# A small GpSimd add at the head of every chunk in the gather passes, with its own SBUF tile

A Trainium2 kernel in raw Bass, reviewed for correctness before it was run.

## The reference

~~~python
import numpy as np
import jax
import jax.numpy as jnp
def _softmax(x, axis=-1):
    return jax.nn.softmax(x, axis=axis)
def _gelu(x):
    return jax.nn.gelu(x, approximate=True)
def _silu(x):
    return jax.nn.silu(x)
def _sigmoid(x):
    return jax.nn.sigmoid(x)
def _layernorm(x, axis=-1, eps=1e-05):
    m = jnp.mean(x, axis=axis, keepdims=True)
    v = jnp.var(x, axis=axis, keepdims=True)
    return (x - m) / jnp.sqrt(v + eps)
def _scatter_add(tgt, idx, src, axis=0):
    return tgt.at[idx].add(src)
def _segment_sum(src, seg, n):
    return jax.ops.segment_sum(src, seg, n)
kernel_name = 'mk_gnn_resnorm_d4_gnn_r32_dc1c43'
def setup_inputs(seed: int=0):
    np.random.seed(seed)
    _w = jnp.asarray
    def _rec_inputs():
        import jax
        import jax.numpy as jnp
        _gk = jax.random.key(seed)
        x = -0.0009044 + 1 * jax.random.normal(jax.random.fold_in(_gk, 1), (3125, 32), jnp.float32)
        _s = jax.random.randint(jax.random.fold_in(_gk, 2), (25000,), 0, 3125, jnp.int32)
        _d = jax.random.randint(jax.random.fold_in(_gk, 3), (25000,), 0, 3125, jnp.int32)
        _loop = jnp.arange(3125, dtype=jnp.int32)
        src = jnp.concatenate([_s, _d, _loop])
        dst = jnp.concatenate([_d, _s, _loop])
        _o = jnp.argsort(dst, stable=True)
        src = src[_o]
        dst = dst[_o]
        edge_attr_2 = -5.09086e-05 + 0.577461 * jax.random.normal(jax.random.fold_in(_gk, 12), (53125, 2), jnp.float32)
        return (x, src, dst, edge_attr_2)
    x, src, dst, edge_attr_2 = _rec_inputs()
    def _L0_gnn_setup():
        import jax, jax.numpy as jnp
        import numpy as np
        N_NODES = 50000
        N_EDGES = 25000
        IN_FEATS = 32
        OUT_FEATS = 32
        NUM_HEADS = 4
        key = jax.random.key(seed)
        ks = jax.random.split(key, 12)
        H, F, IN = (NUM_HEADS, OUT_FEATS, IN_FEATS)
        h = jax.random.normal(ks[0], (N_NODES, IN), dtype=jnp.float32)
        src = jax.random.randint(ks[1], (N_EDGES,), 0, N_NODES, dtype=jnp.int64)
        dst = jax.random.randint(ks[2], (N_EDGES,), 0, N_NODES, dtype=jnp.int64)
        s = 0.1
        W_gat = jax.random.normal(ks[3], (IN, H * F), dtype=jnp.float32) * s
        attn_l = jax.random.normal(ks[4], (H, F), dtype=jnp.float32) * s
        attn_r = jax.random.normal(ks[5], (H, F), dtype=jnp.float32) * s
        W_ih = jax.random.normal(ks[6], (3 * F, H * F), dtype=jnp.float32) * s
        W_hh = jax.random.normal(ks[7], (3 * F, F), dtype=jnp.float32) * s
        b_ih = jax.random.normal(ks[8], (3 * F,), dtype=jnp.float32) * s
        b_hh = jax.random.normal(ks[9], (3 * F,), dtype=jnp.float32) * s
        return {'h': h, 'W_gat': W_gat, 'attn_l': attn_l, 'attn_r': attn_r, 'W_ih': W_ih, 'W_hh': W_hh, 'b_ih': b_ih, 'b_hh': b_hh, 'src': src, 'dst': dst}
    _L0_gnn_all = _L0_gnn_setup()
    _L0_gnn_in = {k: v for k, v in _L0_gnn_all.items() if k in ('W_gat', 'attn_l', 'attn_r', 'W_ih', 'W_hh', 'b_ih', 'b_hh')}
    del _L0_gnn_all
    def _L1_gnn_setup():
        import jax, jax.numpy as jnp
        import numpy as np
        N_NODES = 3125
        N_EDGES = 50000
        D = 32
        K = 3
        NEG_SLOPE = 0.2
        key = jax.random.key(seed)
        ks = jax.random.split(key, 10)
        s = 1.0 / np.sqrt(D)
        return {'u': jax.random.normal(ks[0], (N_NODES, D), jnp.float32), 'lambda_max': jnp.full((1,), 2.0, jnp.float32), 'edge_src': jax.random.randint(ks[1], (N_EDGES,), 0, N_NODES, jnp.int32), 'edge_dst': jax.random.randint(ks[2], (N_EDGES,), 0, N_NODES, jnp.int32), 'cheb_W': jax.random.normal(ks[3], (K * D, D), jnp.float32) * s, 'cheb_b': jnp.zeros((D,), jnp.float32), 'src_W': jax.random.normal(ks[4], (D, D), jnp.float32) * s, 'src_b': jnp.zeros((D,), jnp.float32), 'dst_W': jax.random.normal(ks[5], (D, D), jnp.float32) * s, 'dst_b': jnp.zeros((D,), jnp.float32), 'attn': jax.random.normal(ks[6], (1, D), jnp.float32) * s}
    _L1_gnn_all = _L1_gnn_setup()
    _L1_gnn_in = {k: v for k, v in _L1_gnn_all.items() if k in ('lambda_max', 'cheb_W', 'cheb_b', 'src_W', 'src_b', 'dst_W', 'dst_b', 'attn')}
    del _L1_gnn_all
    def _L2_gnn_setup():
        import jax, jax.numpy as jnp
        import numpy as np
        N_NODES = 50000
        N_EDGES = 50000
        F_IN = 32
        F_OUT = 32
        BASIS = (4, 4)
        def _tent_basis(u, n):
            centers = jnp.linspace(-1.0, 1.0, n, dtype=u.dtype)
            h = 2.0 / (n - 1)
            return jnp.maximum(0.0, 1.0 - jnp.abs(u[:, None] - centers[None, :]) / h)
        key = jax.random.key(seed)
        k1, k2, k3, k4, k5 = jax.random.split(key, 5)
        x = jax.random.normal(k1, (N_NODES, F_IN), dtype=jnp.float32)
        edge_attr = jax.random.uniform(k2, (N_EDGES, 2), dtype=jnp.float32, minval=-1.0, maxval=1.0)
        weight = jax.random.uniform(k3, (*BASIS, F_IN, F_OUT), dtype=jnp.float32, minval=-0.05, maxval=0.05)
        src = jax.random.randint(k4, (N_EDGES,), 0, N_NODES)
        tgt = jax.random.randint(k5, (N_EDGES,), 0, N_NODES)
        edge_index = jnp.stack([tgt, src], axis=0).astype(jnp.int64)
        return {'x': x, 'edge_attr': edge_attr, 'weight': weight, 'edge_index': edge_index}
    _L2_gnn_all = _L2_gnn_setup()
    _L2_gnn_in = {k: v for k, v in _L2_gnn_all.items() if k in ('weight',)}
    del _L2_gnn_all
    def _L3_gnn_setup():
        import jax, jax.numpy as jnp
        import numpy as np
        EPS = 1e-12
        def _agnn_conv(x, edge_index, beta):
            N = x.shape[0]
            loops = jnp.arange(N, dtype=edge_index.dtype)
            src = jnp.concatenate([edge_index[0], loops])
            dst = jnp.concatenate([edge_index[1], loops])
            norm = jnp.sqrt(jnp.sum(x * x, axis=-1, keepdims=True))
            x_norm = x / jnp.maximum(norm, EPS)
            alpha = beta[0] * jnp.sum(x_norm[dst] * x_norm[src], axis=-1)
            amax = jax.ops.segment_max(alpha, dst, num_segments=N)
            ex = jnp.exp(alpha - amax[dst])
            denom = jax.ops.segment_sum(ex, dst, num_segments=N)
            w = ex / jnp.maximum(denom[dst], EPS)
            out = jax.ops.segment_sum(w[:, None] * x[src], dst, num_segments=N)
            return out
        key = jax.random.key(seed)
        k1, k2 = jax.random.split(key)
        N, D, E = (50000, 32, 50000)
        x = jax.random.normal(k1, (N, D), dtype=jnp.float32)
        edge_index = jax.random.randint(k2, (2, E), 0, N, dtype=jnp.int64)
        beta = jnp.ones((1,), dtype=jnp.float32)
        return {'x': x, 'edge_index': edge_index, 'beta': beta}
    _L3_gnn_all = _L3_gnn_setup()
    _L3_gnn_in = {k: v for k, v in _L3_gnn_all.items() if k in ('beta',)}
    del _L3_gnn_all
    return {'x': x, 'src': src, 'dst': dst, 'edge_attr_2': edge_attr_2, 'L0_gnn_W_gat': _L0_gnn_in['W_gat'], 'L0_gnn_attn_l': _L0_gnn_in['attn_l'], 'L0_gnn_attn_r': _L0_gnn_in['attn_r'], 'L0_gnn_W_ih': _L0_gnn_in['W_ih'], 'L0_gnn_W_hh': _L0_gnn_in['W_hh'], 'L0_gnn_b_ih': _L0_gnn_in['b_ih'], 'L0_gnn_b_hh': _L0_gnn_in['b_hh'], 'L1_gnn_lambda_max': _L1_gnn_in['lambda_max'], 'L1_gnn_cheb_W': _L1_gnn_in['cheb_W'], 'L1_gnn_cheb_b': _L1_gnn_in['cheb_b'], 'L1_gnn_src_W': _L1_gnn_in['src_W'], 'L1_gnn_src_b': _L1_gnn_in['src_b'], 'L1_gnn_dst_W': _L1_gnn_in['dst_W'], 'L1_gnn_dst_b': _L1_gnn_in['dst_b'], 'L1_gnn_attn': _L1_gnn_in['attn'], 'L2_gnn_weight': _L2_gnn_in['weight'], 'L3_gnn_beta': _L3_gnn_in['beta']}
def reference(x, src, dst, edge_attr_2, L0_gnn_W_gat, L0_gnn_attn_l, L0_gnn_attn_r, L0_gnn_W_ih, L0_gnn_W_hh, L0_gnn_b_ih, L0_gnn_b_hh, L1_gnn_lambda_max, L1_gnn_cheb_W, L1_gnn_cheb_b, L1_gnn_src_W, L1_gnn_src_b, L1_gnn_dst_W, L1_gnn_dst_b, L1_gnn_attn, L2_gnn_weight, L3_gnn_beta):
    import jax
    import jax.numpy as jnp
    def _L0_gnn_ref(h, W_gat, attn_l, attn_r, W_ih, W_hh, b_ih, b_hh, src, dst):
        import jax, jax.numpy as jnp
        import numpy as np
        N_NODES = 50000
        N_EDGES = 25000
        IN_FEATS = 32
        OUT_FEATS = 32
        NUM_HEADS = 4
        N = h.shape[0]
        H, F = attn_l.shape
        feat = (h @ W_gat).reshape(N, H, F)
        el = jnp.einsum('nhf,hf->nh', feat, attn_l)
        er = jnp.einsum('nhf,hf->nh', feat, attn_r)
        e = jax.nn.leaky_relu(el[src] + er[dst], 0.2)
        emax = jax.ops.segment_max(e, dst, num_segments=N)
        ee = jnp.exp(e - emax[dst])
        denom = jax.ops.segment_sum(ee, dst, num_segments=N)
        alpha = ee / denom[dst]
        msg = feat[src] * alpha[:, :, None]
        agg = jax.ops.segment_sum(msg, dst, num_segments=N)
        x = agg.reshape(N, H * F)
        gi = x @ W_ih.T + b_ih
        gh = h @ W_hh.T + b_hh
        i_r, i_z, i_n = jnp.split(gi, 3, axis=1)
        h_r, h_z, h_n = jnp.split(gh, 3, axis=1)
        r = jax.nn.sigmoid(i_r + h_r)
        z = jax.nn.sigmoid(i_z + h_z)
        n = jnp.tanh(i_n + r * h_n)
        h_new = (1.0 - z) * n + z * h
        return jax.nn.elu(h_new)
    def _L1_gnn_ref(u, lambda_max, edge_src, edge_dst, cheb_W, cheb_b, src_W, src_b, dst_W, dst_b, attn):
        import jax, jax.numpy as jnp
        import numpy as np
        N_NODES = 3125
        N_EDGES = 50000
        D = 32
        K = 3
        NEG_SLOPE = 0.2
        N = u.shape[0]
        deg = jnp.zeros((N,), u.dtype).at[edge_dst].add(1.0)
        Dinv = jnp.clip(deg, 1.0, None) ** (-0.5)
        def unnL(x):
            m = (x * Dinv[:, None])[edge_src]
            agg = jax.ops.segment_sum(m, edge_dst, num_segments=N)
            return agg * Dinv[:, None]
        re_norm = 2.0 / lambda_max
        X0 = u
        Xt = [X0]
        X1 = X0
        if K > 1:
            h = unnL(X0)
            X1 = -re_norm * h + X0 * (re_norm - 1.0)
            Xt.append(X1)
        for _ in range(2, K):
            h = unnL(X1)
            Xi = -2.0 * re_norm * h + X1 * (2.0 * (re_norm - 1.0)) - X0
            Xt.append(Xi)
            X0, X1 = (X1, Xi)
        Xcat = jnp.concatenate(Xt, axis=1)
        hc = jax.nn.relu(Xcat @ cheb_W + cheb_b)
        H = attn.shape[0]
        fsrc = (hc @ src_W + src_b).reshape(N, H, -1)
        fdst = (hc @ dst_W + dst_b).reshape(N, H, -1)
        e = jax.nn.leaky_relu(fsrc[edge_src] + fdst[edge_dst], NEG_SLOPE)
        logits = jnp.einsum('ehd,hd->eh', e, attn)
        mx = jax.ops.segment_max(logits, edge_dst, num_segments=N)
        mx = jnp.where(jnp.isfinite(mx), mx, 0.0)
        ex = jnp.exp(logits - mx[edge_dst])
        den = jax.ops.segment_sum(ex, edge_dst, num_segments=N)
        a = ex / jnp.where(den > 0, den, 1.0)[edge_dst]
        msg = fsrc[edge_src] * a[:, :, None]
        out = jax.ops.segment_sum(msg, edge_dst, num_segments=N)
        return out.squeeze(1)
    def _L2_gnn_ref(x, edge_attr, weight, edge_index):
        import jax, jax.numpy as jnp
        import numpy as np
        N_NODES = 50000
        N_EDGES = 50000
        F_IN = 32
        F_OUT = 32
        BASIS = (4, 4)
        def _tent_basis(u, n):
            centers = jnp.linspace(-1.0, 1.0, n, dtype=u.dtype)
            h = 2.0 / (n - 1)
            return jnp.maximum(0.0, 1.0 - jnp.abs(u[:, None] - centers[None, :]) / h)
        k1, k2, f_in, f_out = weight.shape
        n_nodes = x.shape[0]
        bu = _tent_basis(edge_attr[:, 0], k1)
        bv = _tent_basis(edge_attr[:, 1], k2)
        basis = (bu[:, :, None] * bv[:, None, :]).reshape(-1, k1 * k2)
        xj = x[edge_index[1]]
        w2 = weight.reshape(k1 * k2, f_in, f_out)
        msg = basis[:, 0:1] * (xj @ w2[0])
        for k in range(1, k1 * k2):
            msg = msg + basis[:, k:k + 1] * (xj @ w2[k])
        out = jax.ops.segment_sum(msg, edge_index[0], num_segments=n_nodes)
        return out
    def _L3_gnn_ref(x, edge_index, beta):
        import jax, jax.numpy as jnp
        import numpy as np
        EPS = 1e-12
        def _agnn_conv(x, edge_index, beta):
            N = x.shape[0]
            loops = jnp.arange(N, dtype=edge_index.dtype)
            src = jnp.concatenate([edge_index[0], loops])
            dst = jnp.concatenate([edge_index[1], loops])
            norm = jnp.sqrt(jnp.sum(x * x, axis=-1, keepdims=True))
            x_norm = x / jnp.maximum(norm, EPS)
            alpha = beta[0] * jnp.sum(x_norm[dst] * x_norm[src], axis=-1)
            amax = jax.ops.segment_max(alpha, dst, num_segments=N)
            ex = jnp.exp(alpha - amax[dst])
            denom = jax.ops.segment_sum(ex, dst, num_segments=N)
            w = ex / jnp.maximum(denom[dst], EPS)
            out = jax.ops.segment_sum(w[:, None] * x[src], dst, num_segments=N)
            return out
        return x + jax.nn.relu(_agnn_conv(x, edge_index, beta))
    edge_index = jnp.stack([src, dst])
    x = _layernorm(x + _L0_gnn_ref(x, L0_gnn_W_gat, L0_gnn_attn_l, L0_gnn_attn_r, L0_gnn_W_ih, L0_gnn_W_hh, L0_gnn_b_ih, L0_gnn_b_hh, src, dst), axis=-1)
    x = _layernorm(x + _L1_gnn_ref(x, L1_gnn_lambda_max, src, dst, L1_gnn_cheb_W, L1_gnn_cheb_b, L1_gnn_src_W, L1_gnn_src_b, L1_gnn_dst_W, L1_gnn_dst_b, L1_gnn_attn), axis=-1)
    x = _layernorm(x + _L2_gnn_ref(x, edge_attr_2, L2_gnn_weight, edge_index), axis=-1)
    x = _layernorm(x + _L3_gnn_ref(x, edge_index, L3_gnn_beta), axis=-1)
    return x
_drawn_inputs = setup_inputs
def setup_inputs(seed=0):
    import zlib
    import numpy as np
    out = dict(_drawn_inputs(seed))
    spreads = {'L1_gnn_cheb_b': (0.0, 0.1), 'L1_gnn_src_b': (0.0, 0.1), 'L1_gnn_dst_b': (0.0, 0.8)}
    factors = {'L0_gnn_attn_l': 3.702, 'L0_gnn_attn_r': 8.0, 'L0_gnn_b_hh': 3.199}
    for name, (base, spread) in spreads.items():
        noise = np.random.default_rng([zlib.crc32(name.encode()), seed]).standard_normal(out[name].shape)
        drawn = base * np.exp(spread * noise) if base else spread * noise
        out[name] = jnp.asarray(drawn.astype(out[name].dtype))
    for name, factor in factors.items():
        out[name] = (out[name] * factor).astype(out[name].dtype)
    return out
~~~

## The kernel before

This version passed the check below.

Parts that the change does not touch are left out, as marked.

~~~python
from contextlib import ExitStack
import concourse.bass as bass
from concourse import mybir
F32 = mybir.dt.float32
I32 = mybir.dt.int32
BF16 = mybir.dt.bfloat16
F16 = mybir.dt.float16
ALU = mybir.AluOpType
ACT = mybir.ActivationFunctionType
X_AXIS = mybir.AxisListType.X
BIG = 1.0e30
TINY = 1.0e-30
SKIP = 1.0e6
LN_EPS = 1.0e-5
NORM_EPS = 1.0e-12
class Count:
    def __init__(self, n=0):
        self.n = n
        self.reg = None
        self.per = 0
    def up(self, k=1):
        self.n += k
        return self.at()
    def at(self, ahead=0):
        if self.reg is None:
            return self.n + ahead
        return self.reg * self.per + (self.n + ahead)
    def enter(self, reg, per):
        self.reg, self.per, self.first = reg, per, self.n
    def leave(self, turns):
        assert self.n - self.first == self.per, (self.n - self.first, self.per)
        self.n = self.first + self.per * turns
        self.reg = None
def gnn_kernel(nc, x, src, dst, edge_attr, W_gat, attn_l, attn_r, W_ih, W_hh, b_ih, b_hh,
               lambda_max, cheb_W, cheb_b, src_W, src_b, dst_W, dst_b, attn, weight, beta, out):
    N, D = x.shape
    E = src.shape[0]
    H = attn_l.shape[0]
    P = 128
    NP = 125
    J = N // NP
    T = E // NP
    L = 25
    CH = T // L
    TURNS = (CH - 3) // 2
    HG = D + 1
    C0 = H * HG + H
    C1 = HG + 1
    W0 = D + 2 * H
    KV, KU = weight.shape[1], weight.shape[0]
    K2 = KU * KV
    assert K2 * D == 512 and KU == KV == 4 and L == J and H * D == P
    assert N == NP * J and E == NP * T and T == CH * L and CH == 2 * TURNS + 3
    GT = 4
    GROUPS = [range(g, min(g + GT, J)) for g in range(0, J, GT)]
    MID = N // 2
    assert MID <= 2048
    BANK = 512
    SLOT = 16
    with ExitStack() as ctx:
        def sb(name, shape, dt=F32):
            return ctx.enter_context(nc.sbuf_tensor(name, shape, dt))
        def sem(name):
            return ctx.enter_context(nc.semaphore(name))
        def dram(name, shape, dt=F32):
            return nc.dram_tensor(name, shape, dt, kind="Internal").ap()
        tab0_dram = dram("tab0_dram", (N, W0))
        tab_cheb_dram = [dram("tab_cheb0_dram", (N, D)), dram("tab_cheb1_dram", (N, D))]
        tab_fsrc_dram = dram("tab_fsrc_dram", (N, D))
        tab_fdst_dram = dram("tab_fdst_dram", (N, D))
        tab_x2_dram = dram("tab_x2_dram", (N, D))
        tab_x3_dram = dram("tab_x3_dram", (N, HG))
        tab_xn_dram = dram("tab_xn_dram", (N, D))
        starts4_dram = dram("starts4_dram", (P * T, H))
        starts32_dram = dram("starts32_dram", (P * T, D))
        scan0_dram = dram("scan0_dram", (P * T, C0))
        scan1_dram = dram("scan1_dram", (P * T, C1))
        scanD_dram = dram("scanD_dram", (P * T, D))
        dst_i = sb("dst_i", [NP, T], I32)
        same = sb("same", [NP, T])
        ident = sb("ident", [P, P])
        ones = sb("ones", [P, P])
        before_qp = sb("before_qp", [P, P])
        before_pq = sb("before_pq", [P, P])
        shift = sb("shift", [P, P])
        carry_qp = sb("carry_qp", [NP, NP])
        carry_pq = sb("carry_pq", [NP, NP])
        no_carry_pq = sb("no_carry_pq", [NP, NP])
        ends = sb("ends", [NP, 4])
        node_i = sb("node_i", [P, J], I32)
        node_f = sb("node_f", [NP, J])
        base_i = sb("base_i", [P, 1], I32)
        base_f = sb("base_f", [NP, 1])
        row_of = sb("row_of", [P, J], I32)
        first_i = sb("first_i", [P, 1], I32)
        end_i = sb("end_i", [P, J], I32)
        start_i = sb("start_i", [P, J], I32)
        mend_get_i = sb("mend_get_i", [P, 1], I32)
        mend_put_i = sb("mend_put_i", [P, 1], I32)
        nodew = sb("nodew", [NP, 13, J])
        idx = sb("idx", [P, 2, L], I32)
        rows = sb("rows", [P, 2, L * W0])
        scan = sb("scan", [P, 2, L * C0])
        edges_d = sb("edges_d", [P, T * D])
        samec = sb("samec", [NP, 2, L])
        brk = sb("brk", [NP, L])
        mrun = sb("mrun", [NP, 2, H, L + 1])
        logit = sb("logit", [NP, H, L])
        rw = sb("rw", [NP, 2, 2, H, L])
        prod = sb("prod", [NP, L, D])
        local = sb("local", [P, C0])
        mended = sb("mended", [P, C0])
        diag = sb("diag", [NP, H, NP])
        cross = sb("cross", [NP, H * NP + H])
        crossT = sb("crossT", [NP, H, NP])
        small = sb("small", [NP, 4, H])
        X = sb("X", [NP, J, D])
        agg = sb("agg", [P, J, C0])
        aggn = sb("aggn", [NP, J, P])
        bigT = sb("bigT", [P, J * NP])
        smallT = sb("smallT", [D + 1, J * NP])
        tab = sb("tab", [P, J, W0])
        scat = sb("scat", [P, J, D])
        work = sb("work", [NP, J, D])
        work2 = sb("work2", [NP, J, D])
        rden = sb("rden", [NP, J, H])
        first_row = sb("first_row", [P, W0])
        attr = sb("attr", [NP, T, 2])
        src_i = sb("src_i", [NP, T], I32)
        src_f = sb("src_f", [NP, T])
        srcc = sb("srcc", [NP, 2, L])
        nodes16 = sb("nodes16", [NP, N], F16)
        stack3 = sb("stack3", [3 * D, D])
        tent = sb("tent", [NP, 2, L, KU])
        basis = sb("basis", [NP, L, KU, KV])
        w_gat = sb("w_gat", [D, P])
        att_lr = sb("att_lr", [D, 2, P])
        w_lr = sb("w_lr", [D, 2 * H])
        w_ih = sb("w_ih", [3 * D, P])
        w_hh = sb("w_hh", [3 * D, D])
        w_ihT = sb("w_ihT", [P, 3 * D])
        w_gatBD = sb("w_gatBD", [P, P])
        w_agg = sb("w_agg", [P, P])
        w_x = sb("w_x", [D + 1, P])
        b_row = sb("b_row", [D + 1, 6 * D])
        w_cheb = sb("w_cheb", [3 * D + 1, D])
        w_sd = sb("w_sd", [D + 1, 2 * D])
        att1 = sb("att1", [NP, D])
        w_spl = sb("w_spl", [P, KU, D])
        scal = sb("scal", [NP, 8])
        ps = ctx.enter_context(nc.psum_tensor("ps", [P, 8, 512], F32))
        consts_made = sem("consts_made")
        scan_cleared = sem("scan_cleared")
        graph_loaded = sem("graph_loaded")
        x_loaded = sem("x_loaded")
        weights_loaded = sem("weights_loaded")
        starts_cleared = sem("starts_cleared")
        vec_done = sem("vec_done")
        vec_for_pe = sem("vec_for_pe")
        pe_for_vec = sem("pe_for_vec")
        group_in_psum = sem("group_in_psum")
        group_copied = sem("group_copied")
        vec_for_act = sem("vec_for_act")
        act_for_vec = sem("act_for_vec")
        vec_for_sync = sem("vec_for_sync")
        vec_for_pool = sem("vec_for_pool")
        table_stored = sem("table_stored")
        dst_rows_in = sem("dst_rows_in")
        scattered = sem("scattered")
        first_in = sem("first_in")
        edges_in = sem("edges_in")
        local_in = sem("local_in")
        agg_in = sem("agg_in")
        idx_in = [sem("idx_in0"), sem("idx_in1")]
        rows_in = [sem("rows_in0"), sem("rows_in1")]
        rows_used = sem("rows_used")
        chunk_scanned = sem("chunk_scanned")
        scan_stored = [sem("scan_stored0"), sem("scan_stored1")]
        edges_filled = sem("edges_filled")
        rows_in_psum = sem("rows_in_psum")
        bx_ready = sem("bx_ready")
        bx_in_psum = sem("bx_in_psum")
        bx_turned = sem("bx_turned")
        msg_in_psum = sem("msg_in_psum")
        msg_moved = sem("msg_moved")
        parts_ready = sem("parts_ready")
        onehot_ready = sem("onehot_ready")
        onehot_used = sem("onehot_used")
        out_stored = sem("out_stored")
        src_grid = src.rearrange("(p t) -> p t", t=T)
        dst_grid = dst.rearrange("(p t) -> p t", t=T)
        def nodes(a):
            return a.rearrange("(p j) c -> p (j c)", j=J)
        PASSES = {
            "gat": (tab0_dram, W0, scan0_dram, C0, H),
            "cheb0": (tab_cheb_dram[0], D, scanD_dram, D, 0),
            "cheb1": (tab_cheb_dram[1], D, scanD_dram, D, 0),
            "gatv2": (tab_fsrc_dram, D, scan1_dram, C1, 1),
            "agnn": (tab_x3_dram, HG, scan1_dram, C1, 1),
        }
        ORDER = list(PASSES)
        def chunks(eng, counts, step):
            before = [c.n for c, per in counts]
            step(0, 0, 0)
            step(1, 1, L)
            counts = [(c, c.n - n if per is None else per) for (c, per), n in zip(counts, before)]
            with eng.Fori(0, TURNS) as turn:
                for c, per in counts:
                    c.enter(turn, per)
                step(2, 0, turn * (2 * L) + 2 * L)
                step(3, 1, turn * (2 * L) + 3 * L)
            for c, per in counts:
                c.leave(TURNS)
            step(CH - 1, 0, (CH - 1) * L)
        bx = aggn[:, :, :].rearrange("p j c -> p (j c)")[:, 0:2 * K2 * D].rearrange("p (s c) -> p s c", s=2)
        bxT = rows[:, 0, 0:2 * KU * NP].rearrange("p (s c) -> p s c", s=2)
        parts = agg[0:NP, :, :].rearrange("p j c -> p (j c)").bitcast(BF16)[:, 0:2 * L * 3 * D]\
            .rearrange("p (b t c) -> p b t c", b=2, t=L)
        def onehot(s):
            return scan[0:NP, s, :].bitcast(BF16)[:, 0:N]
        with nc.Block() as block:
            @block.sync
            def _(sp):
                vec_sync, scanned = Count(), Count()
                gathered = [Count(), Count()]
                sp.dma_start(dst_i[:, :], dst_grid).then_inc(graph_loaded, SLOT)
                sp.dma_start(src_i[:, :], src_grid).then_inc(weights_loaded, SLOT)
                sp.dma_start(X[:, :, :].rearrange("p j c -> p (j c)"), nodes(x)).then_inc(x_loaded, SLOT)
                for t, a in [
                    (w_gat[:, :], W_gat),
                    (att_lr[:, 0, :], attn_l.rearrange("h f -> (h f)").partition_broadcast(D)),
                    (att_lr[:, 1, :], attn_r.rearrange("h f -> (h f)").partition_broadcast(D)),
                    (w_ih[:, :], W_ih),
                    (w_hh[:, :], W_hh),
                    (b_row[D:D + 1, 0:3 * D], b_ih.rearrange("(a n) -> a n", a=1)),
                    (b_row[D:D + 1, 3 * D:6 * D], b_hh.rearrange("(a n) -> a n", a=1)),
                    (w_cheb[0:3 * D, :], cheb_W),
                    (w_cheb[3 * D:3 * D + 1, :], cheb_b.rearrange("(a n) -> a n", a=1)),
                    (w_sd[0:D, 0:D], src_W),
                    (w_sd[0:D, D:2 * D], dst_W),
                    (w_sd[D:D + 1, 0:D], src_b.rearrange("(a n) -> a n", a=1)),
                    (w_sd[D:D + 1, D:2 * D], dst_b.rearrange("(a n) -> a n", a=1)),
                    (att1[:, :], attn.rearrange("h f -> (h f)").partition_broadcast(NP)),
                    (scal[:, 0:1], lambda_max.partition_broadcast(NP)),
                    (scal[:, 1:2], beta.partition_broadcast(NP)),
                    (attr[:, :, :].rearrange("p t c -> p (t c)"), edge_attr.rearrange("(p t) c -> p (t c)", t=T)),
                ]:
                    sp.dma_start(t, a).then_inc(weights_loaded, SLOT)
                for u in range(KU):
                    sp.dma_start(w_spl[:, u, :], weight[u].rearrange("v f o -> (v f) o"))\
                        .then_inc(weights_loaded, SLOT)
                sp.wait_ge(scan_cleared, 1)
                sp.dma_start(starts4_dram.rearrange("(p t) c -> p (t c)", t=T), scan[:, 0, 0:T * H])\
                    .then_inc(starts_cleared, SLOT)
                whole = scan[:, :, :].rearrange("p b c -> p (b c)")
                flat = starts32_dram.rearrange("(p t) c -> p (t c)", t=T)
                for a in range(0, T * D, 2 * L * C0):
                    sp.dma_start(flat[:, a:a + 2 * L * C0], whole).then_inc(starts_cleared, SLOT)
                def store_table(a, t):
                    sp.wait_ge(vec_for_sync, vec_sync.up())
                    sp.dma_start(nodes(a), t).then_inc(table_stored, SLOT)
                def load_edges(a, width, lots):
                    sp.wait_ge(scattered, lots * SLOT)
                    sp.dma_start(edges_d[:, 0:T * width], a.rearrange("(p t) c -> p (t c)", t=T))\
                        .then_inc(edges_in, SLOT)
                def run_pass(name):
                    table, width, scan_dram, C, heads = PASSES[name]
                    grid = scan_dram.rearrange("(p t) c -> p (t c)", t=T)
                    def step(k, b, t0):
                        if gathered[b].n or k >= 2:
                            sp.wait_ge(rows_in[b], gathered[b].at())
                        sp.dma_start(idx[0:NP, b, :], src_grid[:, bass.ds(t0, L)]).then_inc(idx_in[b], SLOT)
                        gathered[b].up(SLOT * L)
                        if k >= 2:
                            store(b, t0 - 2 * L)
                    def store(b, t0):
                        sp.wait_ge(chunk_scanned, scanned.up())
                        sp.dma_start(grid[:, bass.ds(t0 * C, L * C)], scan[:, b, 0:L * C])\
                            .then_inc(scan_stored[b], SLOT)
                    chunks(sp, [(gathered[0], SLOT * L), (gathered[1], SLOT * L), (scanned, 2)], step)
                    store(1, (CH - 2) * L)
                    store(0, (CH - 1) * L)
                tabf = tab[:, :, :].rearrange("p j c -> p (j c)")
                scatf = scat[:, :, :].rearrange("p j c -> p (j c)")
                store_table(tab0_dram, tabf[0:NP, :])
                load_edges(starts4_dram, H, J)
                run_pass("gat")
                store_table(tab_cheb_dram[0], tabf[0:NP, 0:J * D])
                run_pass("cheb0")
                store_table(tab_cheb_dram[1], tabf[0:NP, 0:J * D])
                run_pass("cheb1")
                store_table(tab_fsrc_dram, tabf[0:NP, 0:J * D])
                store_table(tab_fdst_dram, scatf[0:NP, :])
                load_edges(starts32_dram, D, 2 * J + 3)
                run_pass("gatv2")
                store_table(tab_x2_dram, scatf[0:NP, :])
                load_edges(starts32_dram, D, 3 * J + 4)
                store_table(tab_x3_dram, tabf[0:NP, 0:J * HG])
                store_table(tab_xn_dram, scatf[0:NP, :])
                load_edges(starts32_dram, D, 4 * J + 4)
                run_pass("agnn")
                sp.wait_ge(vec_for_sync, vec_sync.up())
                sp.dma_start(nodes(out), X[:, :, :].rearrange("p j c -> p (j c)")).then_inc(out_stored, SLOT)
                sp.wait_ge(out_stored, SLOT)
                for b in range(2):
                    sp.wait_ge(scan_stored[b], len(ORDER) * SLOT * ((CH + 1 - b) // 2))
                sp.wait_ge(table_stored, 8 * SLOT)
                sp.wait_ge(scattered, (4 * J + len(ORDER)) * SLOT)
            @block.gpsimd
            def _(pool):
                vec_pool, used = Count(), Count()
                loaded = [Count(), Count()]
                put = Count()
                stored = [Count(), Count()]
                tables = Count()
                pool.memset(ones[:, :], 1.0).then_inc(consts_made, 1)
                pool.memset(row_of[:, :], 0).then_inc(consts_made, 1)
                pool.memset(first_i[:, :], 0).then_inc(consts_made, 1)
                pool.memset(end_i[:, :], 0).then_inc(consts_made, 1)
                pool.memset(start_i[:, :], int(SKIP)).then_inc(consts_made, 1)
                pool.memset(mend_get_i[:, :], 0).then_inc(consts_made, 1)
                pool.memset(mend_put_i[:, :], int(SKIP)).then_inc(consts_made, 1)
                pool.memset(idx[:, :, :], 0).then_inc(consts_made, 1)
                pool.iota(node_i[:, :], [[1, J]], base=0, channel_multiplier=J).then_inc(consts_made, 1)
                pool.iota(base_i[:, :], [[1, 1]], base=0, channel_multiplier=T).then_inc(consts_made, 1)
                pool.iota(nodes16[:, :], [[1, N]], base=-MID, channel_multiplier=0,
                          allow_small_or_imprecise_dtypes=True).then_inc(consts_made, 1)
                pool.wait_ge(consts_made, 11)
                for t, op, base, cm, st in [
                    (ident, ALU.is_equal, 0, 1, -1),
                    (before_qp, ALU.is_gt, 0, -1, 1),
                    (before_pq, ALU.is_gt, 0, 1, -1),
                    (shift, ALU.is_equal, 1, 1, -1),
                ]:
                    pool.affine_select(t[:, :], ones[:, :], [[st, P]], op, 0.0, base=base,
                                       channel_multiplier=cm).then_inc(consts_made, 1)
                def gather(o, table, index, s):
                    pool.indirect_dma_start(o, None, table, bass.IndirectOffsetOnAxis(index, 0)).then_inc(s, SLOT)
                def scatter(table, index, rows_, last):
                    pool.indirect_dma_start(table, bass.IndirectOffsetOnAxis(index, 0), rows_, None,
                                            bounds_check=last, oob_is_err=False).then_inc(scattered, SLOT)
                    put.up(SLOT)
                def scatter_starts(a, c):
                    for j in range(J):
                        scatter(a, start_i[:, j:j + 1], scat[:, j, 0:c], E - 1)
                def run_pass(name):
                    table, width, scan_dram, C, heads = PASSES[name]
                    n = ORDER.index(name)
                    if heads:
                        free, count = rows_used, used
                    else:
                        free, count = chunk_scanned, Count(n * CH)
                    def step(k, b, t0):
                        pool.wait_ge(idx_in[b], loaded[b].up(SLOT))
                        if k >= 2:
                            pool.wait_ge(free, count.up())
                        for t in range(L):
                            gather(rows[:, b, t * width:(t + 1) * width], table, idx[:, b, t:t + 1], rows_in[b])
                    chunks(pool, [(loaded[0], SLOT), (loaded[1], SLOT), (count, 2)], step)
                    count.up(2)
                    for b in range(2):
                        pool.wait_ge(scan_stored[b], stored[b].up(SLOT * ((CH + 1 - b) // 2)))
                    gather(local[:, 0:C], scan_dram, mend_get_i[:, 0:1], local_in)
                    pool.wait_ge(vec_for_pool, vec_pool.up())
                    scatter(scan_dram, mend_put_i[:, 0:1], mended[:, 0:C], E - 1)
                    pool.wait_ge(scattered, put.at())
                    for j in range(J):
                        gather(agg[:, j, 0:C], scan_dram, end_i[:, j:j + 1], agg_in)
                pool.wait_ge(vec_for_pool, vec_pool.up())
                for j in range(J):
                    gather(edges_d[:, j * T:(j + 1) * T].bitcast(I32), dst_grid, row_of[:, j:j + 1], dst_rows_in)
                pool.wait_ge(table_stored, tables.up(SLOT))
                gather(first_row[:, 0:W0], tab0_dram, first_i[:, 0:1], first_in)
                pool.wait_ge(vec_for_pool, vec_pool.up())
                pool.wait_ge(starts_cleared, SLOT * (1 + T * D // (2 * L * C0)))
                scatter_starts(starts4_dram, H)
                run_pass("gat")
                for name in ("cheb0", "cheb1"):
                    pool.wait_ge(table_stored, tables.up(SLOT))
                    run_pass(name)
                pool.wait_ge(vec_for_sync, 5)
                scatter_starts(starts32_dram, D)
                pool.wait_ge(table_stored, tables.up(2 * SLOT))
                gather(first_row[:, 0:D], tab_fdst_dram, first_i[:, 0:1], first_in)
                run_pass("gatv2")
                pool.wait_ge(vec_for_sync, 6)
                scatter_starts(starts32_dram, D)
                pool.wait_ge(table_stored, tables.up(SLOT))
                gather(first_row[:, 0:D], tab_x2_dram, first_i[:, 0:1], first_in)
                pool.wait_ge(vec_for_sync, 8)
                scatter_starts(starts32_dram, D)
                pool.wait_ge(table_stored, tables.up(2 * SLOT))
                gather(first_row[:, 0:D], tab_xn_dram, first_i[:, 0:1], first_in)
                run_pass("agnn")
            @block.tensor
            def _(pe):
                operand, group, copied = Count(), Count(), Count()
                def in_groups(product):
                    for tiles in GROUPS:
                        n = group.n
                        if n >= 2:
                            pe.wait_ge(group_copied, n - 1)
                        for a, j in enumerate(tiles):
                            ins = product(ps[:, n % 2, :], a, j)
                        ins.then_inc(group_in_psum, 1)
                        group.up()
                def all_copied():
                    pe.wait_ge(group_copied, group.n)
                def tile_T(t, j):
                    return t[:, j * NP:(j + 1) * NP]
                def mend(name):
                    table, width, scan_dram, C, heads = PASSES[name]
                    if heads == 0:
                        pe.wait_ge(chunk_scanned, (ORDER.index(name) + 1) * CH)
                        pe.matmul(ps[0:NP, 6, 0:C], carry_qp[:, :], scan[0:NP, 0, (L - 1) * C:L * C],
                                  start=True, stop=True).then_inc(pe_for_vec, 1)
                        return
                    pe.wait_ge(vec_for_pe, operand.up())
                    for h in range(heads):
                        ins = pe.matmul(ps[0:NP, 6, h * NP:(h + 1) * NP], ones[0:NP, 0:NP], diag[:, h, :],
                                        start=True, stop=True)
                    ins.then_inc(pe_for_vec, 1)
                    pe.wait_ge(vec_for_pe, operand.up())
                    for h in range(heads):
                        ins = pe.transpose(ps[0:NP, 7, h * NP:(h + 1) * NP], cross[:, h * NP:(h + 1) * NP],
                                           ident[0:NP, 0:NP])
                    ins.then_inc(pe_for_vec, 1)
                    pe.wait_ge(vec_for_pe, operand.up())
                    for h in range(heads):
                        at = (L - 1) * C + h * HG
                        ins = pe.matmul(ps[0:NP, 6, h * HG:(h + 1) * HG], crossT[:, h, :],
                                        scan[0:NP, 0, at:at + HG], start=True, stop=True)
                    ins.then_inc(pe_for_vec, 1)
                def spline_messages():
                    made, turned = Count(), Count()
                    moved = Count()
                    def messages(b, t):
                        s = (L * b + t) % 2
                        pe.wait_ge(bx_turned, turned.up())
                        bank, at = 4 + 2 * b + t // 16, (t % 16) * D
                        for u in range(KU):
                            ins = pe.matmul(ps[0:NP, bank, at:at + D], bxT[:, s, u * NP:(u + 1) * NP],
                                            w_spl[:, u, :], start=(u == 0), stop=(u == KU - 1))
                        ins.then_inc(msg_in_psum, 1)
                    def step(k, b, t0):
                        if k >= 2:
                            pe.wait_ge(msg_moved, moved.up())
                        for t in range(L):
                            s = (L * b + t) % 2
                            pe.wait_ge(bx_ready, made.up())
                            for u in range(KU):
                                ins = pe.transpose(ps[:, s, u * NP:(u + 1) * NP],
                                                   bx[:, s, u * KV * D:(u + 1) * KV * D], ident[0:NP, 0:NP])
                            ins.then_inc(bx_in_psum, 1)
                            if t >= 1:
                                messages(b, t - 1)
                        messages(b, L - 1)
                    chunks(pe, [(made, 2 * L), (turned, 2 * L), (moved, 2)], step)
                def sum_into_sources():
                    hot, part = Count(), Count()
                    def step(k, b, t0):
                        pe.wait_ge(parts_ready, part.up())
                        for t in range(L):
                            s = (L * b + t) % 2
                            pe.wait_ge(onehot_ready, hot.up())
                            for at in range(0, N, BANK):
                                n = min(BANK, N - at)
                                ins = pe.matmul(ps[0:3 * D, at // BANK, 0:n], parts[:, b, t, :],
                                                onehot(s)[:, at:at + n], start=(k == 0 and t == 0),
                                                stop=(k == CH - 1 and t == L - 1))
                            ins.then_inc(onehot_used, 1)
                    chunks(pe, [(hot, 2 * L), (part, 2)], step)
                pe.wait_ge(consts_made, 15)
                pe.wait_ge(weights_loaded, SLOT * (18 + KU))
                pe.transpose(ps[:, 2, 0:3 * D], w_ih[:, :], ident[0:3 * D, 0:3 * D])
                pe.transpose(ps[:, 2, 3 * D:4 * D], w_gat[:, :], ident[0:D, 0:D])
                pe.transpose(ps[0:D, 3, 0:3 * D], w_hh[:, :], ident[0:3 * D, 0:3 * D]).then_inc(pe_for_vec, 1)
                pe.wait_ge(x_loaded, SLOT)
                in_groups(lambda bank, a, j: pe.transpose(bank[0:D, a * NP:(a + 1) * NP], X[:, j, :],
                                                          ident[0:NP, 0:NP]))
                pe.wait_ge(vec_for_pe, operand.up())
                pe.matmul(ps[0:NP, 4, 0:NP], ones[0:NP, 0:NP], diag[:, 0, :], start=True, stop=True)
                pe.matmul(ps[0:NP, 4, NP:2 * NP], ones[0:NP, 0:NP], diag[:, 1, :], start=True, stop=True)\
                    .then_inc(pe_for_vec, 1)
                pe.wait_ge(vec_for_pe, operand.up())
                pe.matmul(ps[:, 5, 0:3 * D], w_gatBD[:, :], w_ihT[:, :], start=True, stop=True)\
                    .then_inc(pe_for_vec, 1)
                pe.wait_ge(vec_for_pe, operand.up())
                all_copied()
                for j in range(J):
                    ins = pe.matmul(ps[0:NP, 3, j * 2 * H:(j + 1) * 2 * H], tile_T(smallT, j)[0:D, :], w_lr[:, :],
                                    start=True, stop=True)
                ins.then_inc(pe_for_vec, 1)
                pe.wait_ge(vec_for_pe, operand.up())
                pe.matmul(ps[0:NP, 4, 2 * NP:2 * NP + 1], shift[0:NP, 0:NP], nodew[:, 0, J - 1:J],
                          start=True, stop=True).then_inc(pe_for_vec, 1)
                mend("gat")
                pe.wait_ge(vec_for_pe, operand.up())
                in_groups(lambda bank, a, j: pe.transpose(bank[:, a * NP:(a + 1) * NP], aggn[:, j, :],
                                                          ident[0:NP, 0:NP]))
                all_copied()
                def gates(bank, a, j):
                    pe.matmul(bank[0:NP, a * P:(a + 1) * P], tile_T(bigT, j), w_agg[:, :], start=True, stop=False)
                    return pe.matmul(bank[0:NP, a * P:(a + 1) * P], tile_T(smallT, j), w_x[:, :],
                                     start=False, stop=True)
                in_groups(gates)
                mend("cheb0")
                mend("cheb1")
                pe.wait_ge(vec_for_pe, operand.up())
                in_groups(lambda bank, a, j: pe.transpose(bank[0:3 * D, a * NP:(a + 1) * NP],
                                                          aggn[:, j, 0:3 * D], ident[0:NP, 0:NP]))
                all_copied()
                in_groups(lambda bank, a, j: pe.matmul(bank[0:D, a * NP:(a + 1) * NP], w_cheb[:, :],
                                                       bigT[0:3 * D + 1, j * NP:(j + 1) * NP],
                                                       start=True, stop=True))
                all_copied()
                in_groups(lambda bank, a, j: pe.matmul(bank[0:NP, a * 2 * D:(a + 1) * 2 * D], tile_T(smallT, j),
                                                       w_sd[:, :], start=True, stop=True))
                mend("gatv2")
                all_copied()
                spline_messages()
                sum_into_sources()
                pe.wait_ge(vec_for_pe, operand.up())
                in_groups(lambda bank, a, j: pe.matmul(bank[0:NP, a * D:(a + 1) * D],
                                                       bigT[0:3 * D, j:N:J], stack3[:, :], start=True, stop=True))
                mend("agnn")
            @block.scalar
            def _(act):
                group, arg, value = Count(), Count(), Count()
                def copy_groups(place, source, func=ACT.Copy):
                    for tiles in GROUPS:
                        bank = ps[:, group.n % 2, :]
                        act.wait_ge(group_in_psum, group.up())
                        nc.scalar.activation(place(tiles), source(bank, len(tiles)), func)\
                            .then_inc(group_copied, 1)
                def apply(func, t):
                    act.wait_ge(vec_for_act, arg.up())
                    nc.scalar.activation(t, t, func).then_inc(act_for_vec, 1)
                def columns(tiles):
                    return slice(tiles[0] * NP, (tiles[-1] + 1) * NP)
                def softmax_pass(heads):
                    def step(k, b, t0):
                        apply(ACT.Exp, rw[:, b, :, 0:heads, :])
                    chunks(act, [(arg, 2)], step)
                    apply(ACT.Exp, cross[:, 0:heads * NP + heads])
                def layer_norm():
                    apply(ACT.Sqrt, nodew[:, 7, :])
                copy_groups(lambda tiles: smallT[0:D, columns(tiles)], lambda bank, n: bank[0:D, 0:n * NP])
                apply(ACT.Sqrt, nodew[:, 4, :])
                softmax_pass(H)
                copy_groups(lambda tiles: bigT[:, columns(tiles)], lambda bank, n: bank[:, 0:n * NP])
                copy_groups(lambda tiles: aggn[:, tiles[0]:tiles[-1] + 1, :].rearrange("p j c -> p (j c)"),
# ... lines 553 to 591 left out
            def _(vec):
# ... lines 593 to 597 left out
                CUM, PREV, DEG, SOME, DINV, DSOME, MEAN, RSTD, RN, ROW, CNT, TMP, SELF = range(13)
# ... lines 599 to 1074 left out
_INS = ["x", "src", "dst", "edge_attr_2", "L0_gnn_W_gat", "L0_gnn_attn_l", "L0_gnn_attn_r", "L0_gnn_W_ih",
# ... lines 1076 to 1078 left out
def kernel(**inputs):
# ... lines 1080 to 1085 left out
    for name in _INS:
        a = np.ascontiguousarray(inputs[name])
        arrays[f"in_{name}"] = a
        args.append(nc.dram_tensor(f"in_{name}", a.shape, mb.dt.from_np(a.dtype), kind="ExternalInput").ap())
    shape = inputs["x"].shape
    out = nc.dram_tensor("out", shape, mb.dt.float32, kind="ExternalOutput").ap()
# ... lines 1092 to 1095 left out
~~~

## The change

The change puts one short GpSimd compute instruction between the waits that open a chunk and the 25 indirect gathers of that chunk. It adds two columns of the constant `ones` into a private two-column tile, `fence`, with one column per chunk buffer. The chunk protocol, its semaphores and the gathered data stay as they were. The instruction marks the boundary between one chunk's descriptor generation and the next on the Pool queue.

~~~diff
--- before.py
+++ after.py
@@ -76,8 +76,9 @@
         scan0_dram = dram("scan0_dram", (P * T, C0))
         scan1_dram = dram("scan1_dram", (P * T, C1))
         scanD_dram = dram("scanD_dram", (P * T, D))
         dst_i = sb("dst_i", [NP, T], I32)
+        fence = sb("fence", [P, 2])
         same = sb("same", [NP, T])
         ident = sb("ident", [P, P])
         ones = sb("ones", [P, P])
         before_qp = sb("before_qp", [P, P])
@@ -353,8 +354,9 @@
                     def step(k, b, t0):
                         pool.wait_ge(idx_in[b], loaded[b].up(SLOT))
                         if k >= 2:
                             pool.wait_ge(free, count.up())
+                        pool.tensor_tensor(fence[:, b:b + 1], ones[:, 0:1], ones[:, 1:2], ALU.add)
                         for t in range(L):
                             gather(rows[:, b, t * width:(t + 1) * width], table, idx[:, b, t:t + 1], rows_in[b])
                     chunks(pool, [(loaded[0], SLOT), (loaded[1], SLOT), (count, 2)], step)
                     count.up(2)
~~~

## The check

The check is the build for the chip, then a run in the instruction-level simulator with its race detector on. The run must end, and the outputs must be finite and agree with the reference within bounds. The ways it can end:

A. it passes
B. a data race: two accesses to the same memory (SBUF, PSUM or DRAM) that nothing orders, a PSUM bank conflict among them
C. a semaphore race: a wait that different increments can meet, or an increment or clear that is not ordered with a wait and can change what the wait sees
D. deadlock or hang: instructions wait on each other for ever, whether the build finds the cycle, the simulator stops, or the run times out
E. NaN or inf turns up in an output or on the way
F. wrong values: finite, but they differ from the reference by more than the check allows
G. a read of memory that was never written or still holds another tile's data, or an access out of bounds
H. the build refuses the kernel: no space, an operand or instruction that the hardware rules do not allow, or a check of the builder such as low-precision accumulation
I. the chip stops the program with an error

## The review, before the run

The changed instruction is `pool.tensor_tensor(fence[:, b:b + 1], ones[:, 0:1], ones[:, 1:2], ALU.add)`. It stands in `step` of the Pool's `run_pass`. It runs 17 times per pass (two steps before the loop, 2 × 7 in `Fori`, one after), so 85 times over five passes.

**Inputs.** `ones` is written once by `pool.memset(ones[:, :], 1.0)`, over all 128 partitions. That memset is one of the eleven increments met by `pool.wait_ge(consts_made, 11)`, which precedes every pass in Pool program order. In the code shown nothing writes `ones` again. The affine selects, the PE matmuls and this add only read it. Both columns are initialised and the read is ordered after the write.

**Output.** `fence` is a new tensor and no other line shown names it. No engine reads it, so no value can reach the result and there is no read-after-write or write-after-read pair. The one conflicting pair is the add against its own earlier execution. Column 0 is written at k = 0, 2, 4, …, 16 and column 1 at the odd chunks, and the columns are reused across passes. The add carries no `then_inc`, so no semaphore records its completion.

**That write-after-write.** This place deserves the least trust. Two writers of one column are both Pool compute instructions on the same partitions. The GPSIMD Engine Reference of the Trainium skill says that core k serves partitions 16k to 16k+15 of every instruction and starts the next after finishing its own share. It warns about reading partitions that a different core wrote. Here each byte is always written by the same core, in program order, with the same value 2.0.

Between two writes to a column there are also 50 gathers and, for k ≥ 2, `pool.wait_ge(free, count.up())`. That wait does not prove the add complete by semaphore, because a gather's completion is not the add's completion. A detector that demands a semaphore for every same-engine overwrite would therefore report it. The PE's accumulating matmuls in `sum_into_sources` overwrite the same PSUM bytes with no completion wait between them, so same-engine overwrites are not all refused. That evidence concerns another engine.

**Semaphore counts.** The add increments nothing, so `loaded`, `count`, `put` and `stored` are unchanged. The per-trip figures `(loaded[0], SLOT), (loaded[1], SLOT), (count, 2)` still match the body. `rows_in[b]` still rises by 16 × 25 = 400 per chunk, as `gathered[b].up(SLOT * L)` expects. `consts_made` stays at 15 for the PE.

**Deadlock.** The add waits on nothing and sits after existing waits, so it closes no cycle. The SBUF port shared with VectorE can delay it, which costs time only.

**Buffers in flight.** The gathers into `rows[:, b, …]` still follow `idx_in[b]` and `free`. The add moves neither wait and touches neither `rows` nor `idx`.

**Space.** The listed SBUF tensors sum to about 203,100 bytes per partition with `fence` included. The SBUF page of the Trainium skill gives about 208 KiB usable, which is 212,992 bytes. Rounding some seventy-five tensors up to 32 bytes would add at most about 2.4 KB, so the build still fits. The 8 bytes inserted after `dst_i` keep every later tensor on a 4-byte boundary.

**Operand rules.** All three operands are fp32 in SBUF, [128, 1], starting at partition 0. No PSUM operand goes to GpSimd. The two inputs are distinct columns of one tensor, and `tensor_tensor` add is an ordinary GpSimd operation.

**Numerics.** No data path includes `fence`; the result is that of the earlier passing version.

The only open suspicion is how strictly the detector treats repeated writes from one Pool core.

Chances: A 0.64, B 0.26, C 0.02, D 0.02, E 0.005, F 0.01, G 0.01, H 0.03, I 0.005.

Forecast: A

## The result

The version failed with a data race.

~~~text
RaceCondition: Single-core race (core 0)
WRITE(fence) without proper synchronization with prior op WRITE(fence) which is Pool instruction #72, but this WRITE is only synchronized with Pool instructions through #20.
Prior Instruction I-578 :  PL TensorTensor wait:S[idx_in0]>=16 out=[dt.float32@fence_set:[[2, 128], [1, 1]]] in=[dt.float32@ones_set:[[128, 128], [1, 1]], dt.float32@ones_set+1:[[128, 128], [1, 1]]] op=AluOpType.add 
Current Instruction I-746 :  PL TensorTensor wait:S[rows_used]>=R[Pool_tmp_743] out=[dt.float32@fence_set:[[2, 128], [1, 1]]] in=[dt.float32@ones_set:[[128, 128], [1, 1]], dt.float32@ones_set+1:[[128, 128], [1, 1]]] op=AluOpType.add 
~~~

## The repair

A later version passed the same check. Against the failing version:

~~~diff
--- before.py
+++ after.py
@@ -168,18 +168,19 @@
         table_stored = sem("table_stored")
         dst_rows_in = sem("dst_rows_in")
         scattered = sem("scattered")
         first_in = sem("first_in")
         edges_in = sem("edges_in")
         local_in = sem("local_in")
         agg_in = sem("agg_in")
         idx_in = [sem("idx_in0"), sem("idx_in1")]
         rows_in = [sem("rows_in0"), sem("rows_in1")]
+        fence_done = sem("fence_done")
         rows_used = sem("rows_used")
         chunk_scanned = sem("chunk_scanned")
         scan_stored = [sem("scan_stored0"), sem("scan_stored1")]
         edges_filled = sem("edges_filled")
         rows_in_psum = sem("rows_in_psum")
         bx_ready = sem("bx_ready")
         bx_in_psum = sem("bx_in_psum")
         bx_turned = sem("bx_turned")
         msg_in_psum = sem("msg_in_psum")
@@ -306,18 +307,19 @@
                 for b in range(2):
                     sp.wait_ge(scan_stored[b], len(ORDER) * SLOT * ((CH + 1 - b) // 2))
                 sp.wait_ge(table_stored, 8 * SLOT)
                 sp.wait_ge(scattered, (4 * J + len(ORDER)) * SLOT)
             @block.gpsimd
             def _(pool):
                 vec_pool, used = Count(), Count()
                 loaded = [Count(), Count()]
                 put = Count()
+                fences = Count()
                 stored = [Count(), Count()]
                 tables = Count()
                 pool.memset(ones[:, :], 1.0).then_inc(consts_made, 1)
                 pool.memset(row_of[:, :], 0).then_inc(consts_made, 1)
                 pool.memset(first_i[:, :], 0).then_inc(consts_made, 1)
                 pool.memset(end_i[:, :], 0).then_inc(consts_made, 1)
                 pool.memset(start_i[:, :], int(SKIP)).then_inc(consts_made, 1)
                 pool.memset(mend_get_i[:, :], 0).then_inc(consts_made, 1)
                 pool.memset(mend_put_i[:, :], int(SKIP)).then_inc(consts_made, 1)
@@ -349,22 +351,26 @@
                     n = ORDER.index(name)
                     if heads:
                         free, count = rows_used, used
                     else:
                         free, count = chunk_scanned, Count(n * CH)
                     def step(k, b, t0):
                         pool.wait_ge(idx_in[b], loaded[b].up(SLOT))
                         if k >= 2:
                             pool.wait_ge(free, count.up())
-                        pool.tensor_tensor(fence[:, b:b + 1], ones[:, 0:1], ones[:, 1:2], ALU.add)
+                        if fences.n:
+                            pool.wait_ge(fence_done, fences.at())
+                        pool.tensor_tensor(fence[:, b:b + 1], ones[:, 0:1], ones[:, 1:2], ALU.add)\
+                            .then_inc(fence_done, 1)
+                        fences.up()
                         for t in range(L):
                             gather(rows[:, b, t * width:(t + 1) * width], table, idx[:, b, t:t + 1], rows_in[b])
-                    chunks(pool, [(loaded[0], SLOT), (loaded[1], SLOT), (count, 2)], step)
+                    chunks(pool, [(loaded[0], SLOT), (loaded[1], SLOT), (count, 2), (fences, 2)], step)
                     count.up(2)
                     for b in range(2):
                         pool.wait_ge(scan_stored[b], stored[b].up(SLOT * ((CH + 1 - b) // 2)))
                     gather(local[:, 0:C], scan_dram, mend_get_i[:, 0:1], local_in)
                     pool.wait_ge(vec_for_pool, vec_pool.up())
                     scatter(scan_dram, mend_put_i[:, 0:1], mended[:, 0:C], E - 1)
                     pool.wait_ge(scattered, put.at())
                     for j in range(J):
                         gather(agg[:, j, 0:C], scan_dram, end_i[:, j:j + 1], agg_in)
~~~

## Which parts matter

Each of these was run through the same check:

- only the part of the repair at lines 177 to 177 (from `rows_used = sem("rows_used")`) of the failing version: failed with a data race, as before
- only the part of the repair at lines 315 to 315 (from `stored = [Count(), Count()]`) of the failing version: failed with a data race, as before
- the repair without its part at lines 358 to 361 (from `pool.tensor_tensor(fence[:, b:b + 1], ones[:, 0:1], ones[:, 1:2], ALU.`) of the failing version: failed with a data race, as before

## Why

**The fault.** The line `pool.tensor_tensor(fence[:, b:b + 1], ones[:, 0:1], ones[:, 1:2], ALU.add)` writes the same two columns again and again, and no `then_inc` records when an execution has completed. A later execution therefore has no semaphore by which to know that an earlier one is done.

**Which two writes collide.** The prior instruction, I-578, carries `wait:S[idx_in0]>=16`. The value 16 is the first result of `loaded[0].up(SLOT)`, so this is step k = 0 of the first pass, `"gat"`. It writes column 0 of `fence`.

The current instruction, I-746, waits for `rows_used` against a register value and also writes column 0. A register value means that it stands inside `Fori`, and column 0 means b = 0, so it is `step(2, 0, …)`. Column 0 had been written only at k = 0 when the first turn reached this line. That makes it the first rewrite of any `fence` column in the run.

**Why the existing waits do not help.** Step 2 waits for `idx_in[0]` and then for `rows_used`. The first leads back, through the sync engine's wait on `rows_in[0]`, to the gathers issued after the k = 0 add. The second is raised in lines left out, and its name points to the same gathers. A gather's completion says nothing about the add's. Among the printed Pool compute instructions only the memsets, iotas and `affine_select`s signal completion, through `consts_made`. The tensor engine waits for that semaphore with `pe.wait_ge(consts_made, 15)`, so order with those early instructions can reach step 2 through other engines.

The tool's numbers fit. Between the last `affine_select` and the first add the Pool issues 25 + 1 + 25 = 51 DMAs: the `dst_rows_in` gathers, one `first_row` gather and `scatter_starts`. If standalone waits are not numbered, the add is 52 places later, and 72 − 52 = 20. Pool #20 would then be the last `affine_select`. No run shows the numbering rule itself.

**The repair.** `.then_inc(fence_done, 1)` attaches a completion signal to the add, and `pool.wait_ge(fence_done, fences.at())` holds each add until all earlier adds have completed. The entry `(fences, 2)` makes the target right inside the loop. In the first pass steps 2 and 3 wait for 2·turn + 2 and 2·turn + 3, and `leave` sets the count to 2 + 2·7 = 16 for the last step of the 17. The next pass starts by waiting for 17.

This is real ordering, within a pass stronger than the column reuse needs, since it waits for the add just before and not only for the one two steps back.

**What the part runs show.** Declaring `fence_done` alone still races, and so does adding `fences = Count()` alone. They only supply names. Taking away the part at lines 358 to 361, which holds the wait, the increment, `fences.up()` and the `(fences, 2)` entry, brings the race back, so the cure lies in that part. No run separates the wait from the increment.

The version before the change, which has no add, also passed. Removing the line is therefore another repair that the evidence supports.

**Not settled.** The tool reported one pair. Whether it would have gone on to report column 1, later turns or later passes was not run. Nor is it shown why the accumulating matmuls on the tensor engine, which also overwrite their own output, pass this detector.

## On a chip

Harm is unlikely in this kernel: nothing shown reads `fence`, and every execution stores 1.0 + 1.0 over the same 128 partitions. The GPSIMD Engine Reference of the Trainium skill says that core k serves the same 16 partitions of every instruction and takes up the next after finishing its own share, so each byte has one writer core in program order. This rests on that page and the code; no chip run is shown, and a `fence` whose value or partitions changed and was read would need the semaphore.

## The review in hindsight

The review found the exact pair. It wrote that the add "carries no `then_inc`, so no semaphore records its completion" and that the wait on `free` "does not prove the add complete by semaphore". It even said that a strict detector "would therefore report it". It then forecast A, giving B 0.26.

The step that went wrong was to lean on two arguments about something else. "Here each byte is always written by the same core, in program order, with the same value 2.0" speaks about damage to data, while the check asks whether anything orders two accesses. "The PE's accumulating matmuls in `sum_into_sources` overwrite the same PSUM bytes" was offered as precedent, although the review itself noted that it "concerns another engine". The forecast still leaned towards that tolerance carrying over to Pool writes in SBUF, which nothing printed had shown.

The Pool code held the better precedent. Its other compute instructions each write a tensor of their own once, each with `.then_inc(consts_made, 1)`. The Pool even waits for itself with `pool.wait_ge(consts_made, 11)` before `affine_select` reads `ones`. The new add was the only printed Pool compute instruction that signalled nothing and the only one that rewrote its output.

## What to carry to other kernels

When a change adds an instruction that writes a fixed scratch location inside a loop, treat its own next execution as the second party to a race, even if nobody reads the result. Ask which semaphore increment shows that instruction complete, its own or that of a later compute instruction on its engine, and which wait meets it before the rewrite, or whether an explicit drain stands between. The completion of DMAs issued later on the same queue did not count here. Judge whether the data can be harmed and whether the detector sees an order as two separate questions, and take precedent from the same engine and memory.
